# A change to a kernel

A Trainium2 kernel in raw Bass. Each change is traced through the code before it is run; then its result is given, and at the end why.

## The inputs

From the reference program:

~~~python
kernel_name = 'mk_metaformer_d1_conv_nhwc256_r2_ea769a'
~~~

The reference program's inputs, by name, type and shape:

~~~text
x: float32 [4, 64, 64, 128]
L0_conv_Wr: float32 [128, 32]
L0_conv_br: float32 [32]
L0_conv_gamma: float32 [32]
L0_conv_beta: float32 [32]
L0_conv_mean: float32 [32]
L0_conv_var: float32 [32]
L0_conv_Ws: float32 [32, 144]
L0_conv_bs: float32 [144]
L0_conv_Wi: float32 [128, 128]
L0_conv_bi: float32 [128]
L0_ffn_W_gat: float32 [128, 16]
L0_ffn_att_src: float32 [4, 4]
L0_ffn_att_dst: float32 [4, 4]
L0_ffn_b_gat: float32 [16]
L0_ffn_ln_gamma: float32 [16]
L0_ffn_ln_beta: float32 [16]
L0_ffn_W1: float32 [4, 128, 256]
L0_ffn_b1: float32 [4, 256]
L0_ffn_W2: float32 [4, 256, 128]
L0_ffn_b2: float32 [4, 128]
L0_ffn_edge_index: int32 [2, 524288]
~~~

## The kernel

This version passes the check below. Parts that the changes do not touch are left out, as marked.

~~~python
from contextlib import ExitStack
import concourse.bass as bass
from concourse import mybir
F32 = mybir.dt.float32
I32 = mybir.dt.int32
ALU = mybir.AluOpType
ACT = mybir.ActivationFunctionType
AX = mybir.AxisListType
P = 128
NB, NY, NX, C = 4, 64, 64, 128
M = NB * NY * NX
PAIRS = NB // 2
TILES = M // P
EDGES = 524288
COLS = EDGES // P
LOG_E, LOG_C = 19, 12
SRC_BITS = 14
SINK = M
KEY_BASE = 2 * M
DROPPED = 4 * M
KK, GROUPS = 9, 16
TAPS = KK * C
CR = 32
HEADS, EXPERTS, HID = 4, 4, 256
HE = HEADS * EXPERTS
ROW = HE + HEADS
NODE = ROW + HEADS
ST = 2 * HEADS + HE
T = 64
MIN_STEPS = 3
MOST_SHARED = 6
BIG = 1.0e30
ROWS = 4
CHUNKS = NY // ROWS
TOK = ROWS * P
LV = 64
SKIP = float(1 << 20)
TR, FA = True, False
def some(n):
    return not isinstance(n, int) or n > 0
def metaformer_block(nc, x, Wr, br, gamma, beta, mean, var, Ws, bs, Wi, bi,
# ... lines 42 to 44 left out
    with ctx:
        def sb(name, shape, dt=F32, where=ctx):
            return where.enter_context(nc.sbuf_tensor("sb_" + name, shape, dt))
        def dram(name, shape, dt=F32):
            return nc.dram_tensor("scr_" + name, shape, dt, kind="Internal").ap()
        def sem(name):
            return ctx.enter_context(nc.semaphore(name))
# ... lines 52 to 60 left out
        state_d = dram("state", [EDGES, ST])
# ... lines 62 to 67 left out
        node = sb("node", [P, TILES, NODE])
# ... lines 69 to 80 left out
        eps = sb("eps", [P, 3])
# ... lines 82 to 84 left out
        endG = sb("endG", [P, 4, TILES])
        posi = sb("posi", [P, 2, TILES], I32)
# ... lines 87 to 92 left out
        bank = [ctx.enter_context(nc.psum_tensor(f"bank{i}", [P, 512], F32)) for i in range(8)]
# ... lines 94 to 149 left out
        last_row = sb("last_row", [P, ROW])
        gat_p = sb("gat_p", [P, 3, HE])
        agg = sb("agg", [P, TILES, ST])
        one4 = sb("one4", [P, 4, TILES])
        gate = sb("gate", [P, TILES, EXPERTS])
# ... lines 155 to 169 left out
        wide = late[:, 0:2 * TILES * HE].rearrange("p (a t f) -> p a t f", a=2, f=HE)
        hx = late[:, 2 * TILES * HE:].rearrange("p (a t h) -> p a t h", a=5, h=HEADS)
        def sems(names):
            return [sem(n) for n in names.split()]
        (ident_zero, consts_made, dst_loaded, src_loaded, params_loaded, small_ready,
# ... lines 175 to 196 left out
        dch_in, dch_used, rows_in, state_out, tnT_back, y_out = (
            sems(f"{n}0 {n}1") for n in ("dch_in", "dch_used", "rows_in", "state_out", "tnT_back", "y_out"))
        (scored, weighed, state_ready, tails_stored, tails_loaded, chain_scored, chain_weighed,
         chain_ready, chain_stored, cprev_loaded, end_found, fix_placed, fix_got, fix_scored,
         fix_weighed, fix_ready, fix_stored, agg_cleared, agg_got) = sems(
            "scored weighed state_ready tails_stored tails_loaded chain_scored chain_weighed "
            "chain_ready chain_stored cprev_loaded end_found fix_placed fix_got fix_scored "
            "fix_weighed fix_ready fix_stored agg_cleared agg_got")
        (ones_ready, late_loaded, joined, join_weighed, agg_var, agg_root, top_ready, top_weighed, gates_ready,
         hid_psum, hid_ready, y_psum, y_taken, mixed) = sems(
            "ones_ready late_loaded joined join_weighed agg_var agg_root top_ready top_weighed gates_ready "
            "hid_psum hid_ready y_psum y_taken mixed")
        tokens_in, out_stored = (sems(f"{n}0 {n}1 {n}2 {n}3") for n in ("tokens_in", "out_stored"))
        def pair_rows(t, q, i2, c):
            return t[2 * q + i2, ds(c * ROWS, ROWS), :, :].rearrange("r x f -> x r f")
        def by_tile(t, i):
            return t.rearrange("(q a y x) -> q y a x", q=PAIRS, a=2, x=NX)[i]
# ... lines 214 to 217 left out
        out_v, x_v = out, x
        def over(row, n, where=1):
            v = row.unsqueeze(where)
            shape = list(v.shape)
            shape[where] = n
            return v.to_broadcast(shape)
        def sort_plan():
            steps, before = LOG_C * (LOG_C - 1) // 2 + 1 + LOG_C, []
            for k in range(LOG_C + 1, LOG_E + 1):
                before.append(steps % 2)
                steps += 1 + k - LOG_C
                before.append(steps % 2)
                steps += 1 + LOG_C
            return before, steps % 2
        key_before, key_at_end = sort_plan()
        sorted_keys = key_bufs[key_at_end]
        def params():
            col = [(bn[:, k:k + 1], v.unsqueeze(1)) for k, v in enumerate((br, gamma, beta, mean, var))]
            return col + [
                (wr[:, :], Wr), (ws[0:CR, :], Ws), (ws[CR:CR + 1, :], bs.unsqueeze(0)), (wi[:, :], Wi),
                (wgat[:, 0:HE], W_gat),
                (att[:, 0], att_src.rearrange("h e -> (h e)").partition_broadcast(P)),
                (att[:, 1], att_dst.rearrange("h e -> (h e)").partition_broadcast(P)),
            ] + [(bi3[j:j + 1, j * C:(j + 1) * C], bi.unsqueeze(0)) for j in range(3)]
        def late_params():
            return ([(gat_p[:, k], v.partition_broadcast(P)) for k, v in enumerate((b_gat, ln_gamma, ln_beta))]
                    + [(w1[:, e], W1[e]) for e in range(EXPERTS)]
                    + [(w2[:, e], W2[e].rearrange("(a p) f -> p a f", a=2)) for e in range(EXPERTS)]
                    + [(b2r[:, :], b2.rearrange("e f -> (e f)").unsqueeze(0))]
                    + [(b1c[:, e], b1[e].rearrange("(a p) -> p a", a=2)) for e in range(EXPERTS)])
        def more(i, n):
            return not isinstance(i, int) or i + n < PAIRS * CHUNKS
        def after(q, c, n):
            if isinstance(c, int) and c + n >= CHUNKS:
                return q + 1, c + n - CHUNKS
            return q, c + n
# ... lines 254 to 267 left out
        def halves(ap, g):
            return ap.rearrange("p (h d l) -> p h d l", d=2, l=1 << g)
        block = ctx.enter_context(nc.Block())
        @block.sync
        def _(sp):
            def put(to, of, s):
                sp.dma_start(to, of).then_inc(s, 16)
# ... lines 275 to 280 left out
            def load_xa(q, c, u):
                for i2 in (0, 1):
                    put(xa[i2::2, u], pair_rows(x_v, q, i2, c), xa_in[u])
            def load_xb(q, c, u):
                for i2 in (0, 1):
                    put(xb[i2::2, u], pair_rows(x_v, q, i2, c), xb_in[u])
# ... lines 287 to 316 left out
            def store_nodes(q):
                sp.wait_ge(node_ready, CHUNKS * (q + 1))
                for i2 in (0, 1):
                    b = (2 * q + i2) * NY * NX
                    part_of = node[i2::2, q * NY:(q + 1) * NY]
                    put(node_d[b:b + NY * NX].rearrange("(y x) f -> x y f", x=NX),
                        part_of[:, :, 0:ROW], node_stored)
                    put(adst_d[b:b + NY * NX].rearrange("(y x) f -> x y f", x=NX),
                        part_of[:, :, ROW:NODE], node_stored)
# ... lines 326 to 351 left out
            with nc.allow_non_contiguous_dma(reason="one key per run"):
                put(chk[0:1, 0:2], borders_d.rearrange("p a -> a p").unsqueeze(0), border_loaded)
            sp.wait_ge(node_stored, 16 * 8)
            put(last_row[:, :], node_d[M - 1].partition_broadcast(P), late_loaded)
            with nc.allow_non_contiguous_dma(reason="columns of a few numbers"):
                for to, of in late_params():
                    put(to, of, late_loaded)
            sp.wait_ge(adst0_loaded, 16)
            sp.wait_ge(starts_scattered, 16 * TILES)
            put(starts_runs[:, 0], adst0[:, :], first_stored)
            sp.wait_ge(first_stored, 16)
            def edge_step(k):
                for u in (0, 1):
                    if some(k):
                        sp.wait_ge(dch_used[u], k)
                    put(dch[:, u], starts_runs[:, ds((2 * k + u) * T, T)], dch_in[u])
                for u in (0, 1):
                    sp.wait_ge(state_ready, 2 * k + u + 1)
                    put(state_runs[:, ds((2 * k + u) * T, T)], state[:, u, 1:], state_out[u])
# ... lines 371 to 382 left out
            for u in (0, 1):
                sp.wait_ge(y_out[u], 16 * PAIRS * CHUNKS // 2)
            for b in range(4):
                put(hid_y[:, b], y_d[b], tokens_in[b])
                put(x2_in[:, b], x2_d[b], tokens_in[b])
            def store_step(q, c4, b):
                g, turn = CHUNKS * q + 4 * c4 + b, CHUNKS // 4 * q + c4
                sp.wait_ge(mixed, g + 1)
                for i2 in (0, 1):
                    put(pair_rows(out_v, q, i2, 4 * c4 + b),
                        x2_in[i2::2, b].rearrange("p (r f) -> p r f", f=C), out_stored[b])
                if more(g, 4):
                    put(hid_y[:, b], y_d[ds(g + 4, 1)].squeeze(0), tokens_in[b])
                    sp.wait_ge(out_stored[b], 32 * (turn + 1))
                    put(x2_in[:, b], x2_d[ds(g + 4, 1)].squeeze(0), tokens_in[b])
# ... lines 398 to 403 left out
            for b in range(4):
                sp.wait_ge(out_stored[b], 32 * PAIRS * CHUNKS // 4)
        @block.gpsimd
        def _(pool):
# ... lines 408 to 430 left out
            zeros = COLS * (HEADS + ST) // (P * LV)
            def gather(to, table, index, s, bound=None):
                kw = {} if bound is None else dict(bounds_check=bound, oob_is_err=False)
                pool.indirect_dma_start(to, None, table, bass.IndirectOffsetOnAxis(ap=index, axis=0),
                                        **kw).then_inc(s, 16)
            def scatter(table, index, of, s, bound):
                pool.indirect_dma_start(table, bass.IndirectOffsetOnAxis(ap=index, axis=0), of, None,
                                        bounds_check=bound, oob_is_err=False).then_inc(s, 16)
            pool.wait_ge(levels_stored, 32)
            pool.wait_ge(keys_stored, 32)
            for n in range(8):
                level, k, h = n // 2 % 2, n // 4, n % 2
                pool.wait_ge(ranked, max(1, n))
                table, index = (level2_d, row1) if level == 0 else (key_rows, row2)
                for c in range(h * P // 2, (h + 1) * P // 2):
# ... lines 446 to 462 left out
            pool.wait_ge(border_ready, 1)
            pool.wait_ge(node_stored, 16 * 8)
            gather(adst0[:, :], adst_d, edge_i[:, 6:7], adst0_loaded)
            gather(endf[:, :], ends_d[0].unsqueeze(1), edge_i[:, 8:9], end_found)
# ... lines 467 to 479 left out
            gather(fixs[:, :], state_d, edge_i[:, 7:8], fix_got, EDGES - 1)
            pool.wait_ge(fix_ready, 1)
            scatter(state_d, edge_i[:, 7:8], fixo[:, :], fix_stored, EDGES - 1)
            pool.wait_ge(fix_stored, 16)
            pool.wait_ge(agg_cleared, 1)
            for t in range(TILES):
                gather(agg[:, t], state_d, posi[:, 0, t:t + 1], agg_got, EDGES - 1)
        @block.tensor
        def _(pe):
            pe.wait_ge(consts_made, 5)
            for n in range(2 * (LOG_E - LOG_C)):
                pe.wait_ge(phase_sorted, n + 1)
                src = key_bufs[key_before[n]]
                for b in range(8):
# ... lines 494 to 496 left out
                    last.then_inc(flipped, 1)
            pe.wait_ge(params_loaded, 16 * len(params()))
            pe.wait_ge(bn_ready, 2)
            def turn_conv(i, u):
                pe.wait_ge(normed1, i + 1)
                if some(i):
                    pe.wait_ge(xnT_ready, i)
                for r in range(ROWS):
                    last = pe.transpose(bank[0][:, r * P:(r + 1) * P], xn[:, u, r], ident[:, :])
                last.then_inc(turned1, 1)
# ... lines 507 to 528 left out
            def turn_tokens(i):
                pe.wait_ge(normed2, i + 1)
                if some(i):
                    pe.wait_ge(tnT_ready, i)
                for r in range(ROWS):
                    last = pe.transpose(bank[6][:, r * P:(r + 1) * P], tn[:, r], ident[:, :])
                last.then_inc(turned2, 1)
            def node_products(i, u):
                pe.wait_ge(tnT_ready, i + 1)
                if some(i):
                    pe.wait_ge(node_ready, i)
                for r in range(ROWS):
                    last = pe.matmul(bank[7][:, r * NODE:(r + 1) * NODE], tnT[:, u, r * P:(r + 1) * P],
                                     wgat[:, :], start=TR, stop=TR)
                last.then_inc(node_psum, 1)
            def chunk_products(q, c2, u):
                i = CHUNKS * q + 2 * c2 + u
                if some(i):
                    turn_tokens(i - 1)
                if more(i, 2):
                    turn_conv(i + 2, u)
                if some(i):
                    node_products(i - 1, 1 - u)
                if more(i, 2):
                    conv_products(i + 2, u)
# ... lines 554 to 556 left out
            def turn_ends(k):
                pe.wait_ge(ends_ordered, k + 1)
                pe.wait_ge(node_ready, PAIRS * CHUNKS if k else 2 * ends_turn - 1)
                for a in (0, 1):
                    last = pe.transpose(bank[7][:, (2 + a) * P:(3 + a) * P], endO[:, a], ident[:, :])
                last.then_inc(ends_turned, 1)
                pe.wait_ge(ends_taken, k + 1)
            over_chunks(pe, chunk_products, 0, halfway)
            over_chunks(pe, chunk_products, halfway, ends_turn)
# ... lines 566 to 569 left out
            turn_ends(1)
            pe.wait_ge(late_loaded, 16 * (1 + len(late_params())))
            pe.wait_ge(ones_ready, 1)
            def experts(g, u, turn):
                pe.wait_ge(tnT_back[u], 16 * (turn + 1))
# ... lines 575 to 599 left out
        def _(act):
            act.wait_ge(params_loaded, 16 * len(params()))
            act.wait_ge(small_ready, 1)
            act.activation(bn[:, 5:6], bn[:, 4:5], ACT.Sqrt, bias=eps[0:CR, 2:3]).then_inc(bn_root, 1)
            n = 0
            for k in range(LOG_C + 1, LOG_E + 1):
# ... lines 606 to 623 left out
            def first_root(i):
                act.wait_ge(stats1, i + 1)
                act.activation(sd[:, 0], mv[:, 0, :, 1], ACT.Sqrt, bias=eps[:, 0:1]).then_inc(root1, 1)
            def take_conv(i, u):
                act.wait_ge(turned1, i + 1)
                if some(i - 1):
                    act.wait_ge(w_psum, i - 1)
                act.activation(xnT[:, u, :, 2:P + 2], bank[0][:, :].rearrange("p (r t) -> p r t", t=P),
                               ACT.Copy).then_inc(xnT_ready, 1)
# ... lines 633 to 652 left out
            def take_tokens(i, u, turn):
                act.wait_ge(conv_done, i + 1)
                act.activation(sd[:, 1], mv[:, 1, :, 1], ACT.Sqrt, bias=eps[:, 1:2]).then_inc(root2, 1)
                act.wait_ge(turned2, i + 1)
                if some(i - 1):
                    act.wait_ge(node_psum, i - 1)
                if some(turn):
                    act.wait_ge(tnT_out[u], 16 * turn)
                act.activation(tnT[:, u], bank[6][:, :], ACT.Copy).then_inc(tnT_ready, 1)
            def node_copies(i):
                act.wait_ge(node_psum, i + 1)
                act.activation(node[:, ds(ROWS * i, ROWS)].rearrange("p r f -> p (r f)"),
                               bank[7][:, 0:ROWS * NODE], ACT.Copy).then_inc(node_ready, 1)
            def chunk_copies(q, c2, u):
                c, i, turn = 2 * c2 + u, CHUNKS * q + 2 * c2 + u, CHUNKS // 2 * q + c2
                if some(i):
                    take_tokens(i - 1, 1 - u, turn if u else turn - 1)
                if more(i, 2):
                    take_conv(i + 2, u)
                if some(i):
                    node_copies(i - 1)
                if more(i, 2):
                    conv_copies(*after(q, c, 2), u, more(i, 3))
# ... lines 676 to 680 left out
            def take_ends(k):
                act.wait_ge(ends_turned, k + 1)
                act.activation(endG[:, 2 * k:2 * k + 2].rearrange("p a t -> p (a t)"),
                               bank[7][:, 2 * P:4 * P], ACT.Copy).then_inc(ends_taken, 1)
            over_chunks(act, chunk_copies, 0, halfway)
            over_chunks(act, chunk_copies, halfway, ends_turn)
# ... lines 687 to 690 left out
            take_ends(1)
            act.wait_ge(late_loaded, 16 * (1 + len(late_params())))
            for u in (0, 1):
                act.wait_ge(tnT_out[u], 16 * (PAIRS * CHUNKS // 2 + 1))
                act.dma_start(tnT_in[:, u], tnT_d[u]).then_inc(tnT_back[u], 16)
            def expert_copies(g, v, turn):
                for n in range(8):
                    act.wait_ge(hid_psum, 8 * g + n + 1)
                    if n == 0 and some(g - 1):
                        act.wait_ge(y_psum, ROWS * (g - 1))
                    act.activation(hid[v][:, n], bank[n % 4][:, :], ACT.Gelu,
                                   bias=b1c[:, n // 2, n % 2:n % 2 + 1]).then_inc(hid_ready, 1)
                act.dma_start(tnT_in[:, v], tnT_d[ds(g + 2, 1)].squeeze(0)).then_inc(tnT_back[v], 16)
                if some(turn):
                    act.wait_ge(y_out[v], 16 * turn)
                for r in range(ROWS):
                    act.wait_ge(y_psum, ROWS * g + r + 1)
                    act.activation(y_new[:, v, r], bank[4 + r][:, :], ACT.Copy).then_inc(y_taken, 1)
                act.wait_ge(y_taken, ROWS * (g + 1))
                act.dma_start(y_d[ds(g, 1)].squeeze(0), y_new[:, v].rearrange("p r f -> p (r f)")).then_inc(y_out[v], 16)
            def edge_exponentials(k, u):
                act.wait_ge(scored, 2 * k + u + 1)
                act.activation(ex[:, :, :, :], ex[:, :, :, :], ACT.Exp).then_inc(weighed, 1)
            steps = act.value_load(cnti[0:1, 0:1], min_val=MIN_STEPS, max_val=COLS // (2 * T))
            shared = act.value_load(cnti[0:1, 2:3], min_val=MIN_STEPS - 1, max_val=MOST_SHARED)
            for g in range(4):
                expert_copies(g, g % 2, g // 2)
            with act.Fori(0, shared) as k:
                for u in (0, 1):
                    for v in (0, 1):
                        expert_copies(4 + 4 * k + 2 * u + v, v, 2 + 2 * k + u)
# ... lines 722 to 729 left out
            for v in (0, 1):
                act.wait_ge(tnT_back[v], 16 * (PAIRS * CHUNKS // 2 + 1))
            act.wait_ge(chain_scored, 1)
            act.activation(che, che, ACT.Exp).then_inc(chain_weighed, 1)
            act.wait_ge(fix_scored, 1)
            act.activation(fixe[:, :, :], fixe[:, :, :], ACT.Exp).then_inc(fix_weighed, 1)
            act.wait_ge(joined, 1)
            act.activation(hx[:, 0:3], hx[:, 0:3], ACT.Exp).then_inc(join_weighed, 1)
            act.wait_ge(agg_var, 1)
            act.activation(one4[:, 1], one4[:, 0], ACT.Sqrt, bias=eps[:, 1:2]).then_inc(agg_root, 1)
            act.wait_ge(top_ready, 1)
            act.activation(one4[:, 1], one4[:, 0], ACT.Exp).then_inc(top_weighed, 1)
        @block.vector
        def _(dve):
            flush = dve.drain
# ... lines 745 to 836 left out
            dve.tensor_copy(lvl2[:, :], sorted_keys[:, LV - 1:COLS:LV]).then_inc(keys_final, 1)
            dve.wait_ge(params_loaded, 16 * len(params()))
            for k in (0, 1):
                dve.tensor_tensor(prod[:, k * HE:(k + 1) * HE], att[:, k], wgat[:, 0:HE], ALU.mult)
# ... lines 841 to 895 left out
            def statistics(k, rows, done):
                for r in range(ROWS):
                    dve.bn_stats(stats[:, k, r], rows(r))
                flush()
                for r in range(ROWS):
                    last = dve.bn_aggr(mv[:, k, r], stats[:, k, r])
                last.then_inc(done, 1)
            def first_stats(i, u, turn):
                dve.wait_ge(xa_in[u], 32 * (turn + 1))
                statistics(0, lambda r: xa[:, u, r], stats1)
            def first_norm(i, u):
                dve.wait_ge(root1, i + 1)
                dve.reciprocal(rstd[:, 0], sd[:, 0])
                flush()
                if some(i - 1):
                    dve.wait_ge(turned1, i - 1)
                for r in range(ROWS):
                    last = dve.tensor_scalar(xn[:, u, r], xa[:, u, r], mv[:, 0, r, 0:1],
                                             rstd[:, 0, r:r + 1], ALU.subtract, ALU.mult)
                last.then_inc(normed1, 1)
            def involve(c, u, r):
                patch = xi[:, ds((ROWS * c + r) * 3 * C, TAPS)]
                dve.tensor_tensor(prod[:, r % 2 * TAPS:(r % 2 + 1) * TAPS].rearrange("p (g f k) -> p g f k", g=GROUPS, k=KK),
                                  patch.rearrange("p (g f k) -> p g f k", g=GROUPS, k=KK),
                                  over(wv[:, u, r].rearrange("p (g k) -> p g k", k=KK), C // GROUPS, 2),
                                  ALU.mult)
                flush()
                dve.tensor_reduce(inv[:, r], prod[:, r % 2 * TAPS:(r % 2 + 1) * TAPS].rearrange("p (o k) -> p o k", k=KK),
                                  AX.X, ALU.add)
            def second_norm(i, u):
                dve.wait_ge(root2, i + 1)
                dve.reciprocal(rstd[:, 1], sd[:, 1])
                flush()
                if some(i):
                    dve.wait_ge(turned2, i)
                for r in range(ROWS):
                    last = dve.tensor_scalar(tn[:, r], xb[:, u, r], mv[:, 1, r, 0:1],
                                             rstd[:, 1, r:r + 1], ALU.subtract, ALU.mult)
                last.then_inc(normed2, 1)
# ... lines 935 to 952 left out
            def c_(k):
                return cnt[:, k:k + 1]
            def order_ends(k):
                dve.wait_ge(ends_loaded, 16 * (5 + 4 * k))
                for a in (0, 1):
                    last = dve.tensor_copy(endO[:, a].rearrange("p (x a) -> p a x", a=2),
                                           endT[:, a].rearrange("p (a x) -> p a x", a=2))
                last.then_inc(ends_ordered, 1)
            def find_positions():
                dve.wait_ge(ends_taken, 1)
                per_step = float(2 * T * P)
                dve.tensor_scalar(cnti[:, 0:1], c_(0), 1.0 / per_step, None, ALU.mult)
# ... lines 965 to 1016 left out
                flush()
                dve.tensor_scalar(posi[:, :], pos[:, :], SKIP, None, ALU.add).then_inc(grid_ready, 1)
            for u in (0, 1):
                first_stats(u, u, 0)
# ... lines 1021 to 1033 left out
            dve.memset(edge_i[:, 2:3], 0).then_inc(prev_zero, 1)
            dve.memset(ones[:, :], 1.0).then_inc(ones_ready, 1)
            def new_sources(k, u):
                if u == 0:
                    dve.wait_ge(keys_in, 16 * (k + 1))
                dve.tensor_scalar(srcs[:, u], keyb[:, 1 + u * T:1 + (u + 1) * T], M - 1, None, ALU.bitwise_and)
                dve.tensor_scalar(clsi[:, :], keyb[:, u * T:1 + (u + 1) * T], SRC_BITS, None, ALU.logical_shift_right)
                if u == 1:
                    dve.tensor_copy(keyb[:, 0:1], keyb[:, 2 * T:])
                    dve.tensor_scalar(keys_at[:, :], keys_at[:, :], 1, None, ALU.add)
                flush()
                dve.tensor_tensor(same[:, u], clsi[:, 1:], clsi[:, :T], ALU.is_equal)
                flush()
                dve.tensor_scalar(reset[:, u], same[:, u], -1.0, BIG, ALU.add, ALU.mult).then_inc(sources_ready, 1)
            order_ends(1)
            dve.wait_ge(border_found, 48)
# ... lines 1050 to 1053 left out
            def e_(k):
                return edge_f[:, k:k + 1]
# ... lines 1056 to 1059 left out
            dve.tensor_scalar(edge_i[:, 6:7], e_(0), float(M - 1), None, ALU.min).then_inc(border_ready, 1)
            for u in (0, 1):
                new_sources(0, u)
            dve.memset(df[:, T], 0.0)
            dve.memset(state[:, 1, T, 0:HEADS], -BIG)
            dve.memset(state[:, 1, T, HEADS:ST], 0.0)
            flush()
# ... lines 1067 to 1129 left out
            flush()
            dve.tensor_tensor(che[:, :, 0], che[:, :, 0], over(chf[:, 4], HEADS, 2), ALU.add).then_inc(chain_scored, 1)
            dve.wait_ge(chain_weighed, 1)
            dve.tensor_tensor(chp[:, :, 0:HEADS], tails[:, :, HEADS:2 * HEADS], che[:, :, 1], ALU.mult)
# ... lines 1134 to 1160 left out
            dve.memset(agg[:, :, 0:HEADS], -BIG)
            dve.memset(agg[:, :, HEADS:ST], 0.0).then_inc(agg_cleared, 1)
            dve.wait_ge(fix_got, 16)
            dve.wait_ge(cprev_loaded, 16)
            dve.tensor_tensor(fixo[:, 0:HEADS], cprev[:, 0:HEADS], fixs[:, 0:HEADS], ALU.max)
            flush()
            dve.tensor_tensor(fixe[:, 0], cprev[:, 0:HEADS], fixo[:, 0:HEADS], ALU.subtract)
            dve.tensor_tensor(fixe[:, 1], fixs[:, 0:HEADS], fixo[:, 0:HEADS], ALU.subtract).then_inc(fix_scored, 1)
            dve.wait_ge(fix_weighed, 1)
            for z, a in ((cprev, 0), (fixs, 1)):
                dve.tensor_tensor(z[:, HEADS:2 * HEADS], z[:, HEADS:2 * HEADS], fixe[:, a], ALU.mult)
                dve.tensor_tensor(z[:, 2 * HEADS:].rearrange("p (h e) -> p h e", e=EXPERTS),
                                  z[:, 2 * HEADS:].rearrange("p (h e) -> p h e", e=EXPERTS),
                                  over(fixe[:, a], EXPERTS, 2), ALU.mult)
            flush()
            dve.tensor_tensor(fixo[:, HEADS:], cprev[:, HEADS:], fixs[:, HEADS:], ALU.add).then_inc(fix_ready, 1)
            dve.wait_ge(late_loaded, 16 * (1 + len(late_params())))
            a_src, a_dst, h_all = node[:, :, HE:ROW], node[:, :, ROW:NODE], node[:, :, 0:HE]
            n_sink, lone = one4[:, 2], one4[:, 3]
            dve.tensor_tensor(hx[:, 1], a_src, a_dst, ALU.add)
            dve.tensor_tensor(hx[:, 2], a_dst, over(last_row[:, HE:ROW], TILES), ALU.add)
            dve.tensor_tensor(n_sink, endG[:, 2], endG[:, 3], ALU.subtract)
            flush()
            for k in (1, 2):
                dve.scalar_tensor_tensor(out=hx[:, k], in0=hx[:, k], scalar=0.2, in1=hx[:, k],
                                         op0=ALU.mult, op1=ALU.max)
            dve.tensor_scalar(lone, n_sink, 0.0, -BIG, ALU.is_equal, ALU.mult)
            flush()
            dve.tensor_tensor(hx[:, 2], hx[:, 2], over(lone, HEADS, 2), ALU.add)
            flush()
            dve.tensor_tensor(hx[:, 3], hx[:, 1], hx[:, 2], ALU.max)
            dve.wait_ge(agg_got, 16 * TILES)
            flush()
            dve.tensor_tensor(hx[:, 3], hx[:, 3], agg[:, :, 0:HEADS], ALU.max)
            flush()
            dve.tensor_tensor(hx[:, 0], agg[:, :, 0:HEADS], hx[:, 3], ALU.subtract)
            dve.tensor_tensor(hx[:, 1], hx[:, 1], hx[:, 3], ALU.subtract)
            dve.tensor_tensor(hx[:, 2], hx[:, 2], hx[:, 3], ALU.subtract).then_inc(joined, 1)
            dve.wait_ge(join_weighed, 1)
            dve.tensor_tensor(hx[:, 2], hx[:, 2], over(n_sink, HEADS, 2), ALU.mult)
            dve.tensor_tensor(hx[:, 3], hx[:, 0], agg[:, :, HEADS:2 * HEADS], ALU.mult)
            def heads(v):
                return v.rearrange("p t (h e) -> p t h e", e=EXPERTS)
            dve.tensor_tensor(heads(wide[:, 0]), heads(agg[:, :, 2 * HEADS:]), over(hx[:, 0], EXPERTS, 3), ALU.mult)
            dve.tensor_tensor(heads(wide[:, 1]), heads(h_all), over(hx[:, 1], EXPERTS, 3), ALU.mult)
            flush()
            dve.tensor_tensor(wide[:, 0], wide[:, 0], wide[:, 1], ALU.add)
            dve.tensor_tensor(hx[:, 3], hx[:, 3], hx[:, 1], ALU.add)
            flush()
            dve.tensor_tensor(heads(wide[:, 1]), heads(over(last_row[:, 0:HE], TILES)), over(hx[:, 2], EXPERTS, 3), ALU.mult)
            dve.scalar_tensor_tensor(out=hx[:, 3], in0=hx[:, 3], scalar=1e-16, in1=hx[:, 2], op0=ALU.add, op1=ALU.add)
            flush()
            dve.tensor_tensor(wide[:, 0], wide[:, 0], wide[:, 1], ALU.add)
            dve.reciprocal(hx[:, 3], hx[:, 3])
            flush()
            dve.tensor_tensor(heads(wide[:, 0]), heads(wide[:, 0]), over(hx[:, 3], EXPERTS, 3), ALU.mult)
            flush()
            dve.tensor_tensor(wide[:, 0], wide[:, 0], over(gat_p[:, 0], TILES), ALU.add)
            flush()
            dve.tensor_reduce(one4[:, 0], wide[:, 0], AX.X, ALU.add)
            flush()
            dve.tensor_scalar(one4[:, 0], one4[:, 0], 1.0 / HE, None, ALU.mult)
            flush()
            dve.tensor_tensor(wide[:, 0], wide[:, 0], over(one4[:, 0], HE, 2), ALU.subtract)
            flush()
            dve.tensor_tensor(wide[:, 1], wide[:, 0], wide[:, 0], ALU.mult)
            flush()
            dve.tensor_reduce(one4[:, 0], wide[:, 1], AX.X, ALU.add)
            flush()
            dve.tensor_scalar(one4[:, 0], one4[:, 0], 1.0 / HE, None, ALU.mult).then_inc(agg_var, 1)
            dve.wait_ge(agg_root, 1)
            dve.reciprocal(one4[:, 1], one4[:, 1])
            flush()
            dve.tensor_tensor(wide[:, 0], wide[:, 0], over(one4[:, 1], HE, 2), ALU.mult)
            flush()
            dve.tensor_tensor(wide[:, 0], wide[:, 0], over(gat_p[:, 1], TILES), ALU.mult)
            flush()
            dve.tensor_tensor(wide[:, 0], wide[:, 0], over(gat_p[:, 2], TILES), ALU.add)
            flush()
            dve.tensor_reduce(hx[:, 0], wide[:, 0].rearrange("p t (h e) -> p t e h", e=EXPERTS), AX.X, ALU.add)
            flush()
            dve.tensor_scalar(hx[:, 0], hx[:, 0], 1.0 / HEADS, None, ALU.mult)
            flush()
            def pick(scores, best, chosen, taken):
                dve.tensor_reduce(best, scores, AX.X, ALU.max)
                flush()
                dve.tensor_tensor(chosen, scores, over(best, EXPERTS, 2), ALU.is_equal)
                dve.memset(taken, 1.0)
                flush()
                for e in range(EXPERTS):
                    dve.tensor_tensor(chosen[:, :, e], chosen[:, :, e], taken, ALU.mult)
                    flush()
                    dve.tensor_tensor(taken, taken, chosen[:, :, e], ALU.subtract)
                    flush()
            pick(hx[:, 0], one4[:, 1], hx[:, 1], one4[:, 2])
            dve.scalar_tensor_tensor(out=hx[:, 0], in0=hx[:, 1], scalar=-BIG, in1=hx[:, 0], op0=ALU.mult, op1=ALU.add)
            flush()
            pick(hx[:, 0], one4[:, 0], hx[:, 2], one4[:, 2])
            dve.tensor_tensor(one4[:, 0], one4[:, 0], one4[:, 1], ALU.subtract).then_inc(top_ready, 1)
            dve.wait_ge(top_weighed, 1)
            dve.tensor_scalar(one4[:, 2], one4[:, 1], 1.0, None, ALU.add)
            flush()
            dve.reciprocal(one4[:, 2], one4[:, 2])
            flush()
            dve.tensor_tensor(one4[:, 3], one4[:, 1], one4[:, 2], ALU.mult)
            dve.tensor_tensor(hx[:, 1], hx[:, 1], over(one4[:, 2], EXPERTS, 2), ALU.mult)
            flush()
            dve.tensor_tensor(hx[:, 2], hx[:, 2], over(one4[:, 3], EXPERTS, 2), ALU.mult)
            flush()
            dve.tensor_tensor(gate[:, :, :], hx[:, 1], hx[:, 2], ALU.add).then_inc(gates_ready, 1)
            flush()
            def mix(g, b, turn):
                dve.wait_ge(tokens_in[b], 32 * (turn + 1))
                for e in range(EXPERTS):
                    for r in range(ROWS):
                        acc = x2_in[:, b, r * C:(r + 1) * C]
                        last = dve.scalar_tensor_tensor(
                            out=acc, in0=hid_y[:, b, (r * EXPERTS + e) * C:(r * EXPERTS + e + 1) * C],
                            scalar=gate[:, ds(ROWS * g + r, 1), e], in1=acc, op0=ALU.mult, op1=ALU.add)
                    if e < EXPERTS - 1:
                        flush()
                last.then_inc(mixed, 1)
            with dve.Fori(0, PAIRS * CHUNKS // 4) as g4:
                for b in range(4):
                    mix(4 * g4 + b, b, g4)
_NAMES = ['x', 'L0_conv_Wr', 'L0_conv_br', 'L0_conv_gamma', 'L0_conv_beta', 'L0_conv_mean',
          'L0_conv_var', 'L0_conv_Ws', 'L0_conv_bs', 'L0_conv_Wi', 'L0_conv_bi', 'L0_ffn_W_gat',
          'L0_ffn_att_src', 'L0_ffn_att_dst', 'L0_ffn_b_gat', 'L0_ffn_ln_gamma',
          'L0_ffn_ln_beta', 'L0_ffn_W1', 'L0_ffn_b1', 'L0_ffn_W2', 'L0_ffn_b2',
          'L0_ffn_edge_index']
def kernel(**inputs):
# ... lines 1292 to 1296 left out
    for name in _NAMES:
        a = np.ascontiguousarray(inputs[name])
        arrays[f"in_{name}"] = a
        args.append(nc.dram_tensor(f"in_{name}", a.shape, mybir.dt.from_np(a.dtype),
                                   kind="ExternalInput").ap())
    out = nc.dram_tensor("out_x", (NB, NY, NX, C), F32, kind="ExternalOutput").ap()
# ... lines 1303 to 1306 left out
~~~

## The check

Each version is built for the chip and then run in the instruction-level simulator with its race detector on. The run must end, and the outputs must be finite and agree with the reference within bounds. A version can fail by a data race, a semaphore race, a deadlock, NaN or inf, wrong values, a read of memory that it has not written, or a refusal by the build. The simulator fills memory that was never written with NaN and refuses most reads of bytes that still belong to an earlier tile. The race detector takes semaphore waits and drains, with what follows from them, as order. Queue order serves between TensorE's matmuls and transposes, except in the row-tile case below; on another engine it does not order a compute instruction's write after an earlier compute instruction's read, whatever the distance. It also counts as data races, when nothing orders them, two engines on one PSUM bank and 32-partition quadrant, reads included; two matmuls from different row tiles of one tiling mode into one bank and quadrant; and two Pool instructions in which different Q7 cores both read or both write the same 16 partitions, the cores being counted from each operand's start partition. A wait on an engine's compute instruction covers its earlier compute instructions. Most reads of SBUF or PSUM bytes last written under another tensor's name are refused, padding included.

## Change 1, to the kernel above

~~~diff
--- before.py
+++ after.py
@@ -202,9 +202,9 @@
             "scored weighed state_ready tails_stored tails_loaded chain_scored chain_weighed "
             "chain_ready chain_stored cprev_loaded end_found fix_placed fix_got fix_scored "
             "fix_weighed fix_ready fix_stored agg_cleared agg_got")
-        (ones_ready, late_loaded, joined, join_weighed, agg_var, agg_root, top_ready, top_weighed, gates_ready,
+        (ones_ready, own_scored, own_weighed, late_loaded, joined, join_weighed, agg_var, agg_root, top_ready, top_weighed,
          hid_psum, hid_ready, y_psum, y_taken, mixed) = sems(
-            "ones_ready late_loaded joined join_weighed agg_var agg_root top_ready top_weighed gates_ready "
+            "ones_ready own_scored own_weighed late_loaded joined join_weighed agg_var agg_root top_ready top_weighed "
             "hid_psum hid_ready y_psum y_taken mixed")
         tokens_in, out_stored = (sems(f"{n}0 {n}1 {n}2 {n}3") for n in ("tokens_in", "out_stored"))
         def pair_rows(t, q, i2, c):
@@ -715,6 +715,8 @@
             shared = act.value_load(cnti[0:1, 2:3], min_val=MIN_STEPS - 1, max_val=MOST_SHARED)
             for g in range(4):
                 expert_copies(g, g % 2, g // 2)
+            act.wait_ge(own_scored, 1)
+            act.activation(hx[:, 0:2], hx[:, 0:2], ACT.Exp).then_inc(own_weighed, 1)
             with act.Fori(0, shared) as k:
                 for u in (0, 1):
                     for v in (0, 1):
@@ -733,12 +735,14 @@
             act.activation(che, che, ACT.Exp).then_inc(chain_weighed, 1)
             act.wait_ge(fix_scored, 1)
             act.activation(fixe[:, :, :], fixe[:, :, :], ACT.Exp).then_inc(fix_weighed, 1)
-            act.wait_ge(joined, 1)
-            act.activation(hx[:, 0:3], hx[:, 0:3], ACT.Exp).then_inc(join_weighed, 1)
-            act.wait_ge(agg_var, 1)
-            act.activation(one4[:, 1], one4[:, 0], ACT.Sqrt, bias=eps[:, 1:2]).then_inc(agg_root, 1)
-            act.wait_ge(top_ready, 1)
-            act.activation(one4[:, 1], one4[:, 0], ACT.Exp).then_inc(top_weighed, 1)
+            for q in range(PAIRS):
+                t = slice(q * TILES // 2, (q + 1) * TILES // 2)
+                act.wait_ge(joined, q + 1)
+                act.activation(hx[:, 0:2, t], hx[:, 0:2, t], ACT.Exp).then_inc(join_weighed, 1)
+                act.wait_ge(agg_var, q + 1)
+                act.activation(one4[:, 1, t], one4[:, 0, t], ACT.Sqrt, bias=eps[:, 1:2]).then_inc(agg_root, 1)
+                act.wait_ge(top_ready, q + 1)
+                act.activation(one4[:, 1, t], one4[:, 0, t], ACT.Exp).then_inc(top_weighed, 1)
         @block.vector
         def _(dve):
             flush = dve.drain
@@ -1060,6 +1064,39 @@
             dve.tensor_scalar(edge_i[:, 6:7], e_(0), float(M - 1), None, ALU.min).then_inc(border_ready, 1)
             for u in (0, 1):
                 new_sources(0, u)
+            def heads(v):
+                return v.rearrange("p t (h e) -> p t h e", e=EXPERTS)
+            n_sink, lone = one4[:, 2], one4[:, 3]
+            a_src, a_dst, h_all = node[:, :, HE:ROW], node[:, :, ROW:NODE], node[:, :, 0:HE]
+            dve.wait_ge(late_loaded, 16 * (1 + len(late_params())))
+            dve.tensor_tensor(hx[:, 0], a_src, a_dst, ALU.add)
+            dve.tensor_tensor(hx[:, 1], a_dst, over(last_row[:, HE:ROW], TILES), ALU.add)
+            dve.tensor_tensor(n_sink, endG[:, 2], endG[:, 3], ALU.subtract)
+            flush()
+            for k in (0, 1):
+                dve.scalar_tensor_tensor(out=hx[:, k], in0=hx[:, k], scalar=0.2, in1=hx[:, k],
+                                         op0=ALU.mult, op1=ALU.max)
+            dve.tensor_scalar(lone, n_sink, 0.0, -BIG, ALU.is_equal, ALU.mult)
+            flush()
+            dve.tensor_tensor(hx[:, 1], hx[:, 1], over(lone, HEADS, 2), ALU.add)
+            flush()
+            dve.tensor_tensor(hx[:, 2], hx[:, 0], hx[:, 1], ALU.max)
+            flush()
+            for k in (0, 1):
+                last = dve.tensor_tensor(hx[:, k], hx[:, k], hx[:, 2], ALU.subtract)
+            last.then_inc(own_scored, 1)
+            dve.wait_ge(own_weighed, 1)
+            dve.tensor_tensor(hx[:, 1], hx[:, 1], over(n_sink, HEADS, 2), ALU.mult)
+            dve.tensor_tensor(heads(wide[:, 0]), heads(h_all), over(hx[:, 0], EXPERTS, 3), ALU.mult)
+            dve.wait_ge(node_stored, 16 * 8)
+            dve.wait_ge(starts_scattered, 16 * TILES)
+            dve.tensor_copy(a_src, hx[:, 2])
+            flush()
+            dve.tensor_tensor(heads(wide[:, 1]), heads(over(last_row[:, 0:HE], TILES)),
+                              over(hx[:, 1], EXPERTS, 3), ALU.mult)
+            dve.tensor_tensor(a_dst, hx[:, 0], hx[:, 1], ALU.add)
+            flush()
+            dve.tensor_tensor(h_all, wide[:, 0], wide[:, 1], ALU.add)
             dve.memset(df[:, T], 0.0)
             dve.memset(state[:, 1, T, 0:HEADS], -BIG)
             dve.memset(state[:, 1, T, HEADS:ST], 0.0)
@@ -1174,101 +1211,84 @@
                                   over(fixe[:, a], EXPERTS, 2), ALU.mult)
             flush()
             dve.tensor_tensor(fixo[:, HEADS:], cprev[:, HEADS:], fixs[:, HEADS:], ALU.add).then_inc(fix_ready, 1)
-            dve.wait_ge(late_loaded, 16 * (1 + len(late_params())))
-            a_src, a_dst, h_all = node[:, :, HE:ROW], node[:, :, ROW:NODE], node[:, :, 0:HE]
-            n_sink, lone = one4[:, 2], one4[:, 3]
-            dve.tensor_tensor(hx[:, 1], a_src, a_dst, ALU.add)
-            dve.tensor_tensor(hx[:, 2], a_dst, over(last_row[:, HE:ROW], TILES), ALU.add)
-            dve.tensor_tensor(n_sink, endG[:, 2], endG[:, 3], ALU.subtract)
-            flush()
-            for k in (1, 2):
-                dve.scalar_tensor_tensor(out=hx[:, k], in0=hx[:, k], scalar=0.2, in1=hx[:, k],
-                                         op0=ALU.mult, op1=ALU.max)
-            dve.tensor_scalar(lone, n_sink, 0.0, -BIG, ALU.is_equal, ALU.mult)
-            flush()
-            dve.tensor_tensor(hx[:, 2], hx[:, 2], over(lone, HEADS, 2), ALU.add)
-            flush()
-            dve.tensor_tensor(hx[:, 3], hx[:, 1], hx[:, 2], ALU.max)
-            dve.wait_ge(agg_got, 16 * TILES)
-            flush()
-            dve.tensor_tensor(hx[:, 3], hx[:, 3], agg[:, :, 0:HEADS], ALU.max)
-            flush()
-            dve.tensor_tensor(hx[:, 0], agg[:, :, 0:HEADS], hx[:, 3], ALU.subtract)
-            dve.tensor_tensor(hx[:, 1], hx[:, 1], hx[:, 3], ALU.subtract)
-            dve.tensor_tensor(hx[:, 2], hx[:, 2], hx[:, 3], ALU.subtract).then_inc(joined, 1)
-            dve.wait_ge(join_weighed, 1)
-            dve.tensor_tensor(hx[:, 2], hx[:, 2], over(n_sink, HEADS, 2), ALU.mult)
-            dve.tensor_tensor(hx[:, 3], hx[:, 0], agg[:, :, HEADS:2 * HEADS], ALU.mult)
-            def heads(v):
-                return v.rearrange("p t (h e) -> p t h e", e=EXPERTS)
-            dve.tensor_tensor(heads(wide[:, 0]), heads(agg[:, :, 2 * HEADS:]), over(hx[:, 0], EXPERTS, 3), ALU.mult)
-            dve.tensor_tensor(heads(wide[:, 1]), heads(h_all), over(hx[:, 1], EXPERTS, 3), ALU.mult)
-            flush()
-            dve.tensor_tensor(wide[:, 0], wide[:, 0], wide[:, 1], ALU.add)
-            dve.tensor_tensor(hx[:, 3], hx[:, 3], hx[:, 1], ALU.add)
-            flush()
-            dve.tensor_tensor(heads(wide[:, 1]), heads(over(last_row[:, 0:HE], TILES)), over(hx[:, 2], EXPERTS, 3), ALU.mult)
-            dve.scalar_tensor_tensor(out=hx[:, 3], in0=hx[:, 3], scalar=1e-16, in1=hx[:, 2], op0=ALU.add, op1=ALU.add)
-            flush()
-            dve.tensor_tensor(wide[:, 0], wide[:, 0], wide[:, 1], ALU.add)
-            dve.reciprocal(hx[:, 3], hx[:, 3])
-            flush()
-            dve.tensor_tensor(heads(wide[:, 0]), heads(wide[:, 0]), over(hx[:, 3], EXPERTS, 3), ALU.mult)
-            flush()
-            dve.tensor_tensor(wide[:, 0], wide[:, 0], over(gat_p[:, 0], TILES), ALU.add)
-            flush()
-            dve.tensor_reduce(one4[:, 0], wide[:, 0], AX.X, ALU.add)
-            flush()
-            dve.tensor_scalar(one4[:, 0], one4[:, 0], 1.0 / HE, None, ALU.mult)
-            flush()
-            dve.tensor_tensor(wide[:, 0], wide[:, 0], over(one4[:, 0], HE, 2), ALU.subtract)
-            flush()
-            dve.tensor_tensor(wide[:, 1], wide[:, 0], wide[:, 0], ALU.mult)
-            flush()
-            dve.tensor_reduce(one4[:, 0], wide[:, 1], AX.X, ALU.add)
-            flush()
-            dve.tensor_scalar(one4[:, 0], one4[:, 0], 1.0 / HE, None, ALU.mult).then_inc(agg_var, 1)
-            dve.wait_ge(agg_root, 1)
-            dve.reciprocal(one4[:, 1], one4[:, 1])
-            flush()
-            dve.tensor_tensor(wide[:, 0], wide[:, 0], over(one4[:, 1], HE, 2), ALU.mult)
-            flush()
-            dve.tensor_tensor(wide[:, 0], wide[:, 0], over(gat_p[:, 1], TILES), ALU.mult)
-            flush()
-            dve.tensor_tensor(wide[:, 0], wide[:, 0], over(gat_p[:, 2], TILES), ALU.add)
-            flush()
-            dve.tensor_reduce(hx[:, 0], wide[:, 0].rearrange("p t (h e) -> p t e h", e=EXPERTS), AX.X, ALU.add)
-            flush()
-            dve.tensor_scalar(hx[:, 0], hx[:, 0], 1.0 / HEADS, None, ALU.mult)
-            flush()
-            def pick(scores, best, chosen, taken):
-                dve.tensor_reduce(best, scores, AX.X, ALU.max)
-                flush()
-                dve.tensor_tensor(chosen, scores, over(best, EXPERTS, 2), ALU.is_equal)
-                dve.memset(taken, 1.0)
-                flush()
-                for e in range(EXPERTS):
-                    dve.tensor_tensor(chosen[:, :, e], chosen[:, :, e], taken, ALU.mult)
-                    flush()
-                    dve.tensor_tensor(taken, taken, chosen[:, :, e], ALU.subtract)
-                    flush()
-            pick(hx[:, 0], one4[:, 1], hx[:, 1], one4[:, 2])
-            dve.scalar_tensor_tensor(out=hx[:, 0], in0=hx[:, 1], scalar=-BIG, in1=hx[:, 0], op0=ALU.mult, op1=ALU.add)
-            flush()
-            pick(hx[:, 0], one4[:, 0], hx[:, 2], one4[:, 2])
-            dve.tensor_tensor(one4[:, 0], one4[:, 0], one4[:, 1], ALU.subtract).then_inc(top_ready, 1)
-            dve.wait_ge(top_weighed, 1)
-            dve.tensor_scalar(one4[:, 2], one4[:, 1], 1.0, None, ALU.add)
-            flush()
-            dve.reciprocal(one4[:, 2], one4[:, 2])
-            flush()
-            dve.tensor_tensor(one4[:, 3], one4[:, 1], one4[:, 2], ALU.mult)
-            dve.tensor_tensor(hx[:, 1], hx[:, 1], over(one4[:, 2], EXPERTS, 2), ALU.mult)
-            flush()
-            dve.tensor_tensor(hx[:, 2], hx[:, 2], over(one4[:, 3], EXPERTS, 2), ALU.mult)
-            flush()
-            dve.tensor_tensor(gate[:, :, :], hx[:, 1], hx[:, 2], ALU.add).then_inc(gates_ready, 1)
-            flush()
+            def route(q):
+                t = slice(q * TILES // 2, (q + 1) * TILES // 2)
+                n = TILES // 2
+                w0, w1_, f0, f1 = wide[:, 0, t], wide[:, 1, t], one4[:, 0, t], one4[:, 1, t]
+                a_, b_, top, den, own = (hx[:, k, t] for k in range(5))
+                dve.wait_ge(agg_got, 16 * n * (q + 1))
+                dve.tensor_tensor(top, agg[:, t, 0:HEADS], node[:, t, HE:ROW], ALU.max)
+                flush()
+                dve.tensor_tensor(a_, agg[:, t, 0:HEADS], top, ALU.subtract)
+                dve.tensor_tensor(b_, node[:, t, HE:ROW], top, ALU.subtract).then_inc(joined, 1)
+                dve.wait_ge(join_weighed, q + 1)
+                dve.tensor_tensor(den, a_, agg[:, t, HEADS:2 * HEADS], ALU.mult)
+                dve.tensor_tensor(own, b_, node[:, t, ROW:NODE], ALU.mult)
+                dve.tensor_tensor(heads(w0), heads(agg[:, t, 2 * HEADS:]), over(a_, EXPERTS, 3), ALU.mult)
+                dve.tensor_tensor(heads(w1_), heads(node[:, t, 0:HE]), over(b_, EXPERTS, 3), ALU.mult)
+                flush()
+                dve.tensor_tensor(w0, w0, w1_, ALU.add)
+                dve.scalar_tensor_tensor(out=den, in0=den, scalar=1e-16, in1=own, op0=ALU.add, op1=ALU.add)
+                flush()
+                dve.reciprocal(den, den)
+                flush()
+                dve.tensor_tensor(heads(w0), heads(w0), over(den, EXPERTS, 3), ALU.mult)
+                flush()
+                dve.tensor_tensor(w0, w0, over(gat_p[:, 0], n), ALU.add)
+                flush()
+                dve.tensor_reduce(f0, w0, AX.X, ALU.add)
+                flush()
+                dve.tensor_scalar(f0, f0, 1.0 / HE, None, ALU.mult)
+                flush()
+                dve.tensor_tensor(w0, w0, over(f0, HE, 2), ALU.subtract)
+                flush()
+                dve.tensor_tensor(w1_, w0, w0, ALU.mult)
+                flush()
+                dve.tensor_reduce(f0, w1_, AX.X, ALU.add)
+                flush()
+                dve.tensor_scalar(f0, f0, 1.0 / HE, None, ALU.mult).then_inc(agg_var, 1)
+                dve.tensor_tensor(w0, w0, over(gat_p[:, 1], n), ALU.mult)
+                dve.wait_ge(agg_root, q + 1)
+                dve.reciprocal(f1, f1)
+                flush()
+                dve.tensor_tensor(w0, w0, over(f1, HE, 2), ALU.mult)
+                flush()
+                dve.tensor_tensor(w0, w0, over(gat_p[:, 2], n), ALU.add)
+                flush()
+                dve.tensor_reduce(a_, w0.rearrange("p t (h e) -> p t e h", e=EXPERTS), AX.X, ALU.add)
+                flush()
+                dve.tensor_scalar(a_, a_, 1.0 / HEADS, None, ALU.mult)
+                flush()
+                def pick(scores, best, chosen, taken):
+                    dve.tensor_reduce(best, scores, AX.X, ALU.max)
+                    dve.memset(taken, 1.0)
+                    flush()
+                    dve.tensor_tensor(chosen, scores, over(best, EXPERTS, 2), ALU.is_equal)
+                    flush()
+                    for e in range(EXPERTS):
+                        dve.tensor_tensor(chosen[:, :, e], chosen[:, :, e], taken, ALU.mult)
+                        flush()
+                        if e < EXPERTS - 1:
+                            dve.tensor_tensor(taken, taken, chosen[:, :, e], ALU.subtract)
+                            flush()
+                f2, f3 = one4[:, 2, t], one4[:, 3, t]
+                pick(a_, f1, b_, f2)
+                dve.scalar_tensor_tensor(out=a_, in0=b_, scalar=-BIG, in1=a_, op0=ALU.mult, op1=ALU.add)
+                flush()
+                pick(a_, f0, top, f2)
+                dve.tensor_tensor(f0, f0, f1, ALU.subtract).then_inc(top_ready, 1)
+                dve.wait_ge(top_weighed, q + 1)
+                dve.tensor_scalar(f2, f1, 1.0, None, ALU.add)
+                flush()
+                dve.reciprocal(f2, f2)
+                flush()
+                dve.tensor_tensor(f3, f1, f2, ALU.mult)
+                dve.tensor_tensor(b_, b_, over(f2, EXPERTS, 2), ALU.mult)
+                flush()
+                dve.tensor_tensor(top, top, over(f3, EXPERTS, 2), ALU.mult)
+                flush()
+                dve.tensor_tensor(gate[:, t], b_, top, ALU.add)
+                flush()
             def mix(g, b, turn):
                 dve.wait_ge(tokens_in[b], 32 * (turn + 1))
                 for e in range(EXPERTS):
@@ -1280,9 +1300,11 @@
                     if e < EXPERTS - 1:
                         flush()
                 last.then_inc(mixed, 1)
-            with dve.Fori(0, PAIRS * CHUNKS // 4) as g4:
-                for b in range(4):
-                    mix(4 * g4 + b, b, g4)
+            for q in range(PAIRS):
+                route(q)
+                with dve.Fori(q * CHUNKS // 4, (q + 1) * CHUNKS // 4) as g4:
+                    for b in range(4):
+                        mix(4 * g4 + b, b, g4)
 _NAMES = ['x', 'L0_conv_Wr', 'L0_conv_br', 'L0_conv_gamma', 'L0_conv_beta', 'L0_conv_mean',
           'L0_conv_var', 'L0_conv_Ws', 'L0_conv_bs', 'L0_conv_Wi', 'L0_conv_bi', 'L0_ffn_W_gat',
           'L0_ffn_att_src', 'L0_ffn_att_dst', 'L0_ffn_b_gat', 'L0_ffn_ln_gamma',
~~~

### Trace

1. Hunks in order.
 - Semaphores: `gates_ready` goes, `own_scored` and `own_weighed` come, a net gain of one.
 - ACT, after the first four `expert_copies`: waits `own_scored` and applies Exp to `hx[:, 0:2]`.
 - ACT tail: one Exp/Sqrt/Exp sequence becomes two, on tile halves 0:64 and 64:128, with waits at q+1.
 - DVE after `new_sources(0,u)`: new block on `hx` 0..2, `wide`, `one4` 2..3, `endG` 2..3, `last_row` and `node`, which it overwrites.
 - DVE tail: whole-grid routing becomes `route(q)`, with `agg_got` waited in halves and `hx` slot 4 in use.
 - Final loop: `route(q)` followed by a `Fori` over half of the mixes.

2. Names and shapes. `hx` is declared with `a=5`, so slot 4 exists, and `own` is written before it is read. A slice such as `hx[:, 0:2, t]` has free dimensions 2, 64, 4, within an access pattern. The mix ranges are 0..3 and 4..7. They give g = 0..15 and 16..31, so q=0 reads gates for tiles 0..63 and q=1 for 64..127. `tokens_in[b]` is awaited at 32*(g4+1), as before. No printed wait uses `gates_ready`.

3. Can `own_scored` deadlock? DVE signals it after `late_loaded`. SP issues those copies after `node_stored` and before `sp.wait_ge(adst0_loaded, 16)`, so SP does not first need the new block. ACT reaches its wait after `take_ends(1)` and four expert steps. PE needs `ones_ready` and `late_loaded` for those; DVE raised the former earlier. The body of `experts` is partly left out, but no printed wait there depends on the edge work. DVE's `starts_scattered` wait comes before it provides edge scans; SP already requires the same count before its first `dch` load. The cycle does not close.

4. Is overwriting `node` safe against DMA readers? `store_nodes` issues four copies for each of two q: 8*16 = 128, the full total of `dve.wait_ge(node_stored, 16 * 8)`. The start scatters are covered by the full `16 * TILES`. Both waits precede `dve.tensor_copy(a_src, hx[:, 2])`.
 Within DVE, `a_src` and `a_dst` are read before the first flush and written much later. `h_all` is read into `wide[:, 0]`, two flushes follow, and only then is it written. The product `hx[:, 1]` by `n_sink` is flushed before `wide[:, 1]` uses it. These close.

5. Algebra of the own part. With m the larger own score, the block saves m in `a_src`, exp(a-m)+n*exp(b-m) in `a_dst`, and the weighted rows in `h_all`. `route` takes max(agg, m), scales by exp(m-top), and adds. That equals the former joint expression. When n is zero, `lone` puts -BIG on the sink score and its exponential vanishes. Multiplying by gamma before the reciprocal root gives the same product. Omitting the last `taken` update changes nothing, because `taken` is refilled by the second `pick` and, after that one, overwritten by `dve.tensor_scalar(f2, f1, 1.0, None, ALU.add)`. The values hold.

6. Where do the inputs of `n_sink` come from? The new early line is `dve.tensor_tensor(n_sink, endG[:, 2], endG[:, 3], ALU.subtract)`. Slots 2 and 3 are written by ACT in `take_ends(1)`: `endG[:, 2 * k:2 * k + 2]`, k=1, with `.then_inc(ends_taken, 1)` making the count 2. Which DVE wait covers that count?
 - `find_positions` waits `ends_taken` at 1, which covers slots 0 and 1 only.
 - `order_ends(1)` waits a load and signals `ends_ordered`; PE can transpose only after that, and ACT can copy only after PE. The producer chain therefore starts with this very DVE call.
 - `border_found` 48 and `late_loaded` follow. The late copies wait for `node_stored`, whose underlying `node_ready` increments all precede `take_ends(1)` on ACT. They do not cover it.
 - `own_weighed` is after `take_ends(1)`, but DVE waits for it after the subtraction.
 
 In the old position, `chain_weighed` and `fix_weighed` came first. Both are increments on ACT compute instructions later than `take_ends(1)`, and a wait on one covers ACT's earlier compute instructions. The move takes the read ahead of both. The printed lines leave ACT's write of `endG[:, 2:4]` and this DVE read unordered. Lines 1050 to 1053, 1056 to 1059 and part of `find_positions` are left out; a wait at 2 there would alter this, but none is printed.

7. Does `late` have other users at this time? Its allocation is left out. `hx` and `wide` are views of it and now are written before the edge loop. Nothing printed shows a conflict, so no finding rests on this.

8. ACT against DVE in the exponentials. The `last` subtraction raises `own_scored`, covering the previous subtraction too. ACT raises `own_weighed` before DVE reads. In `route(0)`, `joined` reaches 1, `agg_var` 1, `top_ready` 1; in `route(1)`, each reaches 2. DVE's multiplication by `gat_p[:, 1]` after the `agg_var` signal writes `w0`, while ACT reads `one4` slot 0 and its bias in `eps` and writes `one4` slot 1. That overlap closes.

9. Is half of `agg_got` a valid signal? Pool issues 128 gathers back to back, `gather(agg[:, t], ..., agg_got, EDGES - 1)`, with no wait between them. The old DVE wait is the total 2048. The new one is `dve.wait_ge(agg_got, 16 * n * (q + 1))`, giving 1024 at q=0 and 2048 at q=1. Gathers 64..127 may be in flight while gather 63 is unfinished. The Trainium skill's page on DMA bandwidth and descriptors says a DMA's engines finish independently and that a later DMA's increments can fill the count of an earlier one on a shared semaphore. So 1024 does not prove that tiles 0..63 landed, and different increments can meet it. The first read, `agg[:, t, 0:HEADS]` with t=0:64, also lacks an order against its gathers. The q=1 wait is the full total and is sound.

10. Weighing. Two faults remain. The `endG` read comes before the edge loop and has no printed order against ACT's write, a data race on SBUF. The partial `agg_got` wait comes much later, is visible entirely in printed lines, and could be reported as a semaphore race or through the unordered `agg` read. The earlier fault is expected to be met first, with the reservation that a few left-out DVE lines could order it. The forecast is a data race, with a semaphore race as the main alternative.

Verdict before the run: it fails with a data race (chance of passing: 9 in 100).

### Result

The version failed with a data race.

~~~text
RaceCondition: Single-core race (core 0)
READ(sb_endG) without proper synchronization with prior op WRITE(sb_endG) which is Activation instruction #471, but this READ is only synchronized with Activation instructions through #470.
Prior Instruction I-6335 : ACT Activation wait:S[ends_turned]>=2 out=[dt.float32@sb_endG_set+256:[[512, 128], [1, 256]]] in=[dt.float32@bank7_set+256:[[512, 128], [1, 256]], 0, 1, 0] func=ActivationFunctionType.Copy  update:S[ends_taken]++1
Current Instruction I-9878 : DVE TensorTensor out=[dt.float32@sb_one4_set+256:[[512, 128], [1, 128]]] in=[dt.float32@sb_endG_set+256:[[512, 128], [1, 128]], dt.float32@sb_endG_set+384:[[512, 128], [1, 128]]] op=AluOpType.subtract 
~~~

## Trying a fix

Step 6 found this fault: I-9878 reads `sb_endG` covered only through ACT #470, while #471 is I-6335. DVE needs `ends_taken` at 2 before that subtraction. Step 9's partial `agg_got` count is mended too: Pool must wait for the first half before issuing the second.

~~~diff
--- before.py
+++ after.py
@@ -484,4 +484,6 @@
             pool.wait_ge(agg_cleared, 1)
             for t in range(TILES):
+                if t == TILES // 2:
+                    pool.wait_ge(agg_got, 16 * TILES // 2)
                 gather(agg[:, t], state_d, posi[:, 0, t:t + 1], agg_got, EDGES - 1)
         @block.tensor
@@ -1072,4 +1074,5 @@
             dve.tensor_tensor(hx[:, 0], a_src, a_dst, ALU.add)
             dve.tensor_tensor(hx[:, 1], a_dst, over(last_row[:, HE:ROW], TILES), ALU.add)
+            dve.wait_ge(ends_taken, 2)
             dve.tensor_tensor(n_sink, endG[:, 2], endG[:, 3], ALU.subtract)
             flush()
~~~

The count of 2 orders ACT's second `endG` copy before the subtraction. ACT and PE reach it without the new DVE block, so no deadlock is expected. The Pool wait makes 1024 mean tiles 0 to 63, and later increments are ordered after the counted ones. No semaphore is added. The main remaining risk is a hidden conflict over `late`, whose allocation and other views are left out. A pass is likelier than not. Chance of passing: 77 in 100.

The patched version passed the check.

The run confirms that the `endG` read is now ordered and that no further fault shows in the simulator; the patched version was not run on a chip. The `ends_taken` wait cures the reported race. The Pool wait makes 1024 sound but adds more order than needed: it gives up overlap between the two halves' gathers. A semaphore per half would keep it. No run tested the Pool hunk alone.

## Why change 1 failed

The rule is the check's own: a read on one engine needs a wait that covers the other engine's write, and a wait on an engine's compute instruction covers its earlier compute instructions. Before the change, the waits on `chain_weighed` and `fix_weighed` stood ahead of the subtraction and gave that cover through later ACT instructions. On a chip, the read without it may take old `endG` values and give wrong sink counts (not run). The Trainium skill's architecture page calls unsynchronised access by parallel engines a real hazard.

The partial gather count was not reached by the failing run. For it the rule is that an increment outside the count is safe if ordered after the wait or after the counted increments, and otherwise it races.

The trace in hindsight. The forecast was right, and step 6 decided it; the message confirms it. Step 6 kept a reservation about left-out DVE lines, and the result settles that none of them orders the pair. Step 3 rested partly on the left-out body of `experts`, and step 7 on the unprinted allocation of `late`; the patched version's pass settles both for the simulator.

To carry over. When a cross-engine read is moved earlier, list the waits it leaves behind, including waits on unrelated later instructions of the producer, and check that a wait still in front of it covers the write. When a total wait on a semaphore shared by DMAs in flight is split into partial counts, treat the partial count as no proof for any particular DMA, unless the increments of the uncounted DMAs are ordered after the counted increments or after the wait.
